# A change to a kernel

A Trainium2 kernel in raw Bass. Each change is traced through the code before it is run; then its result is given, and at the end why.

## The inputs

From the reference program:

~~~python
kernel_name = 'mk_rec_standalone_d1_rec_r8_07e430'
~~~

The reference program's inputs, by name, type and shape:

~~~text
r_dense_x: float32 [2048, 13]
r_sparse_idx: int32 [2048, 26, 4]
L0_rec_emb_tables: float32 [26, 12500, 64]
L0_rec_bot_W0: float32 [512, 13]
L0_rec_bot_b0: float32 [512]
L0_rec_bot_W1: float32 [256, 512]
L0_rec_bot_b1: float32 [256]
L0_rec_bot_W2: float32 [64, 256]
L0_rec_bot_b2: float32 [64]
L0_rec_top_W0: float32 [512, 415]
L0_rec_top_b0: float32 [512]
L0_rec_top_W1: float32 [256, 512]
L0_rec_top_b1: float32 [256]
L0_rec_top_W2: float32 [1, 256]
L0_rec_top_b2: float32 [1]
~~~

## The kernel

This version passes the check below.

~~~python
from contextlib import ExitStack
import concourse.bass as bass
from concourse import mybir
F32 = mybir.dt.float32
BF16 = mybir.dt.bfloat16
F16 = mybir.dt.float16
I32 = mybir.dt.int32
ALU = mybir.AluOpType
ACT = mybir.ActivationFunctionType
AX = mybir.AxisListType
P = 128
Q = 32
MOST_KEPT = 6
CHUNKS = 98
HALF = CHUNKS // 2
EIGHT = 8
SPANS = ((2, 6), (3, 6), (3, 4), (3, 6), (3, 6), (2, 6))
MASK_RING = 8
AHEAD = 5
FETCH_RING = 8
SUMS_RING = 4
PIECES = 3
PART = 7
RAW_RING = 4
SHARES = (3, 3, 8, 8, 8, 8, 3, 3, 1, 3, 3, 3)
SUMS_AT = (1, 0, 1, 1, 1, 1, 5, 1, 0, 1, 1, 0)
STAGES = len(SHARES)
ACT_SAMPLES, DVE_SAMPLES = (0, 1, 2, 3), ()
US_HEAD, US_PAIR, US_SPLIT, US_STEP, US_DENSE, US_MARGIN = 6.0, 10.1, 21.0, 6.3, 22.0, 25.0
def dlrm_kernel(nc, dense, sparse_idx, kept_idx, emb, kept_rows, bw0, bb0, bw1, bb1, bw2, bb2, tw0x, tw0z, tb0, tw1, tb1,
                tw2, tb2, split_rows, out):
    dense_in, samples = dense.shape
    _, tables, lookups = sparse_idx.shape
    rows_per_table = emb.shape[1]
    dim = emb.shape[2]
    groups = samples // P
    lanes = P
    vectors = tables + 1
    assert 2 * dim == P and vectors <= Q and CHUNKS * P >= rows_per_table
    assert sum(size for size, _ in SPANS) == groups and SPANS[0][1] == MOST_KEPT
    h1, h2 = bw0.shape[1], bw1.shape[2]
    t1, t2 = tw0x.shape[1], tw1.shape[2]
    kb1, kb2, kt1, kt2 = h1 // P, h2 // P, t1 // P, t2 // P
    assert kb1 == kt1 == 4 and kb2 == kt2 == 2
    column_sets = -(-vectors // 4)
    columns = 4 * column_sets
    most_fetched = tables - min(kept for _, kept in SPANS)
    first_kept = tables - MOST_KEPT
    octets = [range(0, 8), range(8, tables // 2)]
    turns = 4
    fours = lanes // turns // 4
    per_group = most_fetched * lookups
    lookups_block = lookups * EIGHT
    blocks = P // lookups_block
    assert lookups_block == 32 and blocks == 4
    mask_columns = HALF * EIGHT
    widest = max(size for size, _ in SPANS)
    assert widest <= 3
    spans, span_of, kept_of, uses, steps = [], {}, [], [], []
    for s, (size, kept) in enumerate(SPANS):
        span = range(len(span_of), len(span_of) + size)
        spans.append(span)
        kept_of.append(kept)
        for g in span:
            span_of[g] = s
        for u in range(MOST_KEPT - kept, MOST_KEPT):
            for h in range(2):
                for g in span:
                    steps.append((len(uses), h, g))
            uses.append((s, u))
    half_end = [max(i for i, (m, h, g) in enumerate(steps) if 2 * m + h == k) + 1 for k in range(2 * len(uses))]
    uses_done = [sum(kept_of[:s + 1]) for s in range(len(spans))]
    units = blocks * len(steps)
    block_at = {}
    for i, (m, h, g) in enumerate(steps):
        for j in range(blocks):
            block_at[m, h, blocks * (g - spans[uses[m][0]][0]) + j] = blocks * i + j
    fetches = [(g, k) for g in range(groups) for k in range((tables - kept_of[span_of[g]]) // 2)]
    fetch_end = [sum(1 for f in fetches if f[0] <= g) for g in range(groups)]
    span_units = [blocks * 2 * kept * size for size, kept in SPANS] + [0]
    units_before = [span_units[0]]
    for g in range(groups):
        s = span_of[g]
        done, size = g - spans[s][0], len(spans[s])
        for stage in range(STAGES):
            part = done * sum(SHARES) + sum(SHARES[:stage + 1])
            units_before.append(sum(span_units[:s + 1]) + span_units[s + 1] * part // (size * sum(SHARES)))
    assert units_before[-1] == units and HALF % PART == 0
    first_halves = 2 * MOST_KEPT
    units_per_half = blocks * SPANS[0][0]
    parts = HALF // PART
    def units_after_stage(g, stage):
        return units_before[g * STAGES + stage + 1]
    def z_samples(g, samples, other):
        samples = samples if span_of[g] < len(spans) - 1 else samples[:2] or other[:2]
        return [(r, q) for r in samples for q in range(4)]
    def spread(g, stage, work, spare=0):
        begin, end = units_before[g * STAGES + stage], units_after_stage(g, stage)
        parts = max(1, end - begin - spare)
        for n in range(parts):
            last = end if n == parts - 1 else begin + n + 1
            yield range(begin + n, min(begin + n + 1, end)), work[len(work) * n // parts:len(work) * (n + 1) // parts], \
                range(begin + n + 1, last)
    landed_at_stage = []
    at = US_HEAD + 2 * US_PAIR + US_SPLIT * first_halves
    for g in range(groups):
        at = max(at, US_HEAD + US_PAIR * (fetch_end[g] - 3))
        for stage in range(STAGES):
            landed = int((at - US_HEAD - US_MARGIN) / US_PAIR)
            needed = fetch_end[g] - (tables - kept_of[span_of[g]]) // 2 + len(octets[0]) if stage == 0 else fetch_end[g]
            before = landed_at_stage[-1] if landed_at_stage else int((at - US_HEAD - US_MARGIN) / US_PAIR)
            landed_at_stage.append(min(max(min(landed, before + SUMS_AT[stage]), needed, before), len(fetches)))
            at += US_DENSE / STAGES
            at += US_STEP / blocks * (units_before[g * STAGES + stage + 1] - units_before[g * STAGES + stage])
    emb_rows = emb.rearrange("t r d -> (t r) d")
    idx_by_lane = sparse_idx.rearrange("(g p) t l -> p g (t l)", p=P)
    with ExitStack() as ctx:
        def sb(name, shape, dt=F32):
            return ctx.enter_context(nc.sbuf_tensor(name, shape, dt))
        def ps(name, shape):
            return ctx.enter_context(nc.psum_tensor(name, shape, F32))
        def sem(name):
            return ctx.enter_context(nc.semaphore(name))
        row_ids = sb("row_ids", [P, groups, per_group], I32)
        base_int = sb("base_int", [P, most_fetched, lookups], I32)
        table_base = sb("table_base", [P, per_group])
        fetched = sb("fetched", [P, FETCH_RING, 2, lookups, dim])
        sums = sb("sums", [P, SUMS_RING, most_fetched // 2, 2, dim])
        identity = sb("identity", [P, P])
        identity_16 = sb("identity_16", [P, P], BF16)
        kept_int = sb("kept_int", [P, MOST_KEPT, groups * blocks], I32)
        part_and_count = sb("part_and_count", [P, max(MOST_KEPT * groups * blocks, mask_columns)], I32)
        kept_part = part_and_count[:, 0:MOST_KEPT * groups * blocks].rearrange("p (t n) -> p t n", t=MOST_KEPT)
        count_int = part_and_count[:, 0:mask_columns]
        kept_lo = sb("kept_lo", [P, MOST_KEPT, groups * blocks])
        kept_code = sb("kept_code", [P, 2, MOST_KEPT, groups * blocks])
        lane_int = sb("lane_int", [P, 1], I32)
        lane_eighth = sb("lane_eighth", [P, 1])
        ramp = sb("ramp", [P, mask_columns], F16)
        lo_mask = sb("lo_mask", [P, 2, widest * blocks, P], BF16)
        code_mask = sb("code_mask", [P, MASK_RING, mask_columns], BF16)
        counts = sb("counts", [P, 2, HALF, lanes], BF16)
        table = sb("table", [P, 2, HALF, PIECES * dim], BF16)
        kept_raw = sb("kept_raw", [P, 2, widest, PIECES * dim])
        kept_sums = sb("kept_sums", [P, 2, widest, MOST_KEPT, dim])
        corner = sb("corner", [P, samples + h1])
        dense_sb = corner[96:96 + dense_in + 1, 0:samples]
        bw0_sb = corner[96:96 + dense_in + 1, samples:samples + h1]
        tw0x_sb = corner[0:dim + 1, 0:t1]
        x_sb = corner[0:dim + 1, t1:t1 + lanes]
        y = corner[0:1, t1 + lanes:t1 + 3 * lanes].rearrange("a (n p) -> a n p", n=2)
        vec = sb("vec", [P, lanes // 2, Q])
        raw = vec.rearrange("p a b -> p (a b)")[:, 0:RAW_RING * PART * dim].rearrange("p (n c d) -> p n c d", n=RAW_RING, d=dim)
        z = sb("z", [P, column_sets, lanes])
        bw1_sb = sb("bw1_sb", [P, kb1, h2])
        bb1_sb = sb("bb1_sb", [P, kb2])
        bw2_sb = sb("bw2_sb", [P, kb2, dim])
        bb2_sb = sb("bb2_sb", [dim, 1])
        bh1 = sb("bh1", [P, kb1, lanes])
        bh2 = sb("bh2", [P, kb2, lanes])
        tw0z_sb = sb("tw0z_sb", [P, column_sets, t1])
        tw1_sb = sb("tw1_sb", [P, kt1, t2])
        tb1_sb = sb("tb1_sb", [P, kt2])
        tw2_sb = sb("tw2_sb", [P, kt2, 1])
        tb2_sb = sb("tb2_sb", [1, 1])
        th1 = sb("th1", [P, kt1, lanes])
        th2 = sb("th2", [P, kt2, lanes])
        count_ps = ps("count_ps", [P, 4, 512])
        kept_ps = ps("kept_ps", [P, 2, 512])
        work_ps = ps("work_ps", [P, 8, P])
        idx_first = sem("idx_first")
        idx_rest = sem("idx_rest")
        kept_idx_in = sem("kept_idx_in")
        bot_loaded = sem("bot_loaded")
        top_loaded = sem("top_loaded")
        base_made = sem("base_made")
        ramp_made = sem("ramp_made")
        ramp_placed = sem("ramp_placed")
        codes_made = sem("codes_made")
        identity_made = sem("identity_made")
        consts_set = sem("consts_set")
        ids_ready = sem("ids_ready")
        gathered = [sem(f"gathered{k}") for k in range(FETCH_RING)]
        summed = sem("summed")
        raw_in = [sem(f"raw_in{n}") for n in range(RAW_RING)]
        high_made = sem("high_made")
        high_placed = sem("high_placed")
        rest_made = sem("rest_made")
        mid_made = sem("mid_made")
        mid_placed = sem("mid_placed")
        low_made = sem("low_made")
        split_out = [sem(f"split_out{n}") for n in range(2)]
        table_in = [sem(f"table_in{n}") for n in range(2)]
        masks_made = sem("masks_made")
        counted = sem("counted")
        low_copied = sem("low_copied")
        high_copied = sem("high_copied")
        multiplied = sem("multiplied")
        kept_copied = sem("kept_copied")
        kept_added = sem("kept_added")
        turned = sem("turned")
        placed_low = sem("placed_low")
        placed_high = sem("placed_high")
        z_done = sem("z_done")
        z_copied_act = sem("z_copied_act")
        z_copied_dve = sem("z_copied_dve")
        top1_done = sem("top1_done")
        top1_relu = sem("top1_relu")
        top2_done = sem("top2_done")
        top2_relu = sem("top2_relu")
        top3_done = sem("top3_done")
        y_ready = sem("y_ready")
        bot1_done = sem("bot1_done")
        bot1_relu = sem("bot1_relu")
        bot2_done = sem("bot2_done")
        bot2_relu = sem("bot2_relu")
        bot3_done = sem("bot3_done")
        x_ready = sem("x_ready")
        stored = [sem(f"stored{n}") for n in range(2)]
        block = ctx.enter_context(nc.Block())
        def z_bank(g, turn):
            if span_of[g] < len(spans) - 1:
                return work_ps
            banks = (count_ps[:, 0:2, :], count_ps[:, 2:4, :], kept_ps[:, :, :])[turn % 3]
            return banks.rearrange("p a (b c) -> p (a b) c", c=P)
        def z_from(bank, r, q):
            return bank[r * Q:(r + 1) * Q, :, r * Q + q:r * Q + columns:4].rearrange("p (h n) j -> p j h n", h=2)
        def counts_to(v, begin, end):
            i, j = divmod(v, blocks)
            first = EIGHT * (4 * j + begin)
            return counts[:, i % 2, :, first:first + EIGHT * (end - begin)].rearrange("p c (q b) -> p q c b", b=EIGHT)
        def counts_from(begin, end):
            return count_ps[:, begin:end, 0:mask_columns].rearrange("p q (c b) -> p q c b", b=EIGHT)
        def kept_out(at):
            return kept_ps[:, at // 2, at % 2 * PIECES * dim:(at % 2 + 1) * PIECES * dim]
        def part_of(b, piece):
            k, j = divmod(b, parts)
            return table[:, k % 2, j * PART:(j + 1) * PART, piece * dim:(piece + 1) * dim]
        def beside(b, n):
            return work_ps[:, 4 * n:4 * n + 4, :].rearrange("p a b -> p (a b)")[:, 0:PART * dim].rearrange("p (c d) -> p c d", d=dim)
        def z_to(turn, r, q):
            by_sample = z[q * Q:(q + 1) * Q, :, :].rearrange("p s (h t n r) -> p s h t n r", h=2, t=turns, n=4)
            return by_sample[:, :, :, turn, :, r]
        @block.sync
        def _(sp):
            def load_part(b):
                k, j = divmod(b, parts)
                if b >= RAW_RING:
                    sp.wait_ge(low_made, b - RAW_RING + 1)
                sp.dma_start(raw[:, b % RAW_RING, :, :],
                             kept_rows[:, k // 2, k % 2 * HALF + j * PART:k % 2 * HALF + (j + 1) * PART, :]
                             ).then_inc(raw_in[b % RAW_RING], 16)
            def load_half(k):
                s, u = uses[k // 2]
                sp.wait_ge(multiplied, half_end[k - 2])
                sp.dma_start(table[:, k % 2, :, :].rearrange("p c d -> p (c d)"), split_rows[2 * u + k % 2]
                             ).then_inc(table_in[k % 2], 16)
            sp.dma_start(row_ids[:, 0, :], idx_by_lane[:, 0, 0:per_group]).then_inc(idx_first, 16)
            sp.dma_start(kept_int[:, :, :], kept_idx).then_inc(kept_idx_in, 16)
            for b in range(RAW_RING):
                load_part(b)
            sp.dma_start(row_ids[:, 1:groups, :], idx_by_lane[:, 1:groups, 0:per_group]).then_inc(idx_rest, 16)
            for b in range(RAW_RING, first_halves * parts):
                load_part(b)
                if b == 3 * parts:
                    sp.dma_start(tw0x_sb[0:dim, :], tw0x).then_inc(top_loaded, 16)
                    sp.dma_start(tw0x_sb[dim:dim + 1, :], tb0.rearrange("(a n) -> a n", a=1)).then_inc(top_loaded, 16)
                    sp.dma_start(tw0z_sb[:, :, :], tw0z).then_inc(top_loaded, 16)
                    sp.dma_start(tw1_sb[:, :, :], tw1).then_inc(top_loaded, 16)
                    sp.dma_start(tb1_sb[:, :], tb1).then_inc(top_loaded, 16)
                    sp.dma_start(tw2_sb[:, :, :], tw2).then_inc(top_loaded, 16)
                    sp.dma_start(tb2_sb[:, :], tb2.rearrange("(a n) -> a n", a=1)).then_inc(top_loaded, 16)
            for n in range(2):
                sp.wait_ge(split_out[n], 16 * MOST_KEPT)
            for k in range(first_halves, 2 * len(uses)):
                load_half(k)
            for n in range(2):
                sp.wait_ge(stored[n], 16 * groups // 2)
        @block.gpsimd
        def _(pool):
            pool.iota(base_int[:, :, :], pattern=[[rows_per_table, most_fetched], [0, lookups]], base=0,
                      channel_multiplier=0).then_inc(base_made, 1)
            pool.iota(count_int, pattern=[[1, mask_columns]], base=0, channel_multiplier=0).then_inc(ramp_made, 1)
            pool.iota(lane_int[:, :], pattern=[[0, 1]], base=0, channel_multiplier=1).then_inc(ramp_made, 1)
            pool.memset(identity[:, :], 0.0).then_inc(identity_made, 1)
            pool.wait_ge(identity_made, 1)
            pool.affine_select(out=identity[:, :], in_=identity[:, :], compare_op=ALU.not_equal, fill=1.0, base=0,
                               pattern=[[-1, P]], channel_multiplier=1).then_inc(identity_made, 1)
            pool.wait_ge(ids_ready, 1)
            for n, (g, k) in enumerate(fetches):
                if n == fetch_end[0]:
                    pool.wait_ge(ids_ready, 2)
                if n >= FETCH_RING:
                    pool.wait_ge(summed, n - FETCH_RING + 1)
                for t in range(2):
                    for l in range(lookups):
                        column = (2 * k + t) * lookups + l
                        pool.indirect_dma_start(
                            out=fetched[:, n % FETCH_RING, t, l, :], out_offset=None, in_=emb_rows,
                            in_offset=bass.IndirectOffsetOnAxis(ap=row_ids[:, g, column:column + 1], axis=0),
                        ).then_inc(gathered[n % FETCH_RING], 16)
        @block.scalar
        def _(act):
            act.dma_start(bw0_sb[1:dense_in + 1, :], bw0).then_inc(bot_loaded, 16)
            act.dma_start(bw0_sb[0:1, :], bb0.rearrange("(a n) -> a n", a=1)).then_inc(bot_loaded, 16)
            act.dma_start(dense_sb[1:dense_in + 1, :], dense).then_inc(bot_loaded, 16)
            act.dma_start(bw1_sb[:, :, :], bw1).then_inc(bot_loaded, 16)
            act.dma_start(bb1_sb[:, :], bb1).then_inc(bot_loaded, 16)
            act.dma_start(bw2_sb[:, :, :], bw2).then_inc(bot_loaded, 16)
            act.dma_start(bb2_sb[:, :], bb2).then_inc(bot_loaded, 16)
            def copy_counts(v):
                i, r = divmod(v, blocks)
                act.wait_ge(counted, v + 1)
                if r == 0 and i >= 2:
                    act.wait_ge(multiplied, i - 1)
                act.activation(counts_to(v, 0, 2), counts_from(0, 2),
                               ACT.Copy).then_inc(low_copied, 1)
            def make_high(b):
                k = b // parts
                if b % parts == 0 and k >= 2:
                    act.wait_ge(multiplied, half_end[k - 2])
                    act.wait_ge(split_out[k % 2], 16 * (k // 2))
                act.wait_ge(raw_in[b % RAW_RING], 16 * (b // RAW_RING + 1))
                act.activation(part_of(b, 0), raw[:, b % RAW_RING, :, :], ACT.Copy).then_inc(high_made, 1)
            def make_mid(b):
                act.wait_ge(rest_made, b + 1)
                act.activation(part_of(b, 1), raw[:, b % RAW_RING, :, :], ACT.Copy).then_inc(mid_made, 1)
            def split_parts(k, begin, end):
                for j in range(begin, end):
                    make_high(parts * k + j)
                    if j > 0:
                        make_mid(parts * k + j - 1)
                if end == parts:
                    make_mid(parts * (k + 1) - 1)
            def store_half(k):
                act.wait_ge(low_made, parts * (k + 1))
                act.dma_start(split_rows[k], table[:, k % 2, :, :].rearrange("p c d -> p (c d)")).then_inc(split_out[k % 2], 16)
            def kept_units(begin, end):
                for unit in range(begin, end):
                    i, r = divmod(unit, blocks)
                    m, h, g = steps[i]
                    s, u = uses[m]
                    if i + 1 < len(steps):
                        copy_counts(blocks * (i + 1) + r)
                    if r == blocks - 1 and h == 1 and g == spans[s][-1]:
                        act.wait_ge(multiplied, i + 1)
                        if m >= 2:
                            act.wait_ge(kept_added, m - 1)
                        for n in range(0, len(spans[s]), 2):
                            size = min(2, len(spans[s]) - n)
                            last = act.activation(kept_raw[:, m % 2, n:n + size, :].rearrange("p g d -> p (g d)"),
                                                  kept_ps[:, n // 2, 0:size * PIECES * dim], ACT.Copy)
                        last.then_inc(kept_copied, 1)
            def beside_stage(g, stage, work, of_group):
                begin, end = units_before[g * STAGES + stage], units_after_stage(g, stage)
                first = begin + 1 if end - begin > 1 else begin
                kept_units(begin, first)
                work(of_group)
                kept_units(first, end)
            def place_low(g, n):
                octet = octets[n]
                at = slice(1 + octet[0], 1 + octet[-1] + 1)
                act.wait_ge(turned, 2 * g + n + 1)
                for unit_range, halves, _ in spread(g, n, (0, 1)):
                    for half in halves:
                        last = act.activation(vec[half * dim:(half + 1) * dim, :, at],
                                              work_ps[0:dim, 0:len(octet), half * dim:(half + 1) * dim].rearrange("p k b -> p b k"),
                                              ACT.Copy)
                    if 1 in halves:
                        last.then_inc(placed_low, 1)
                    kept_units(unit_range.start, unit_range.stop)
            def copy_z(g, turn):
                for n, (unit_range, copies, rest) in enumerate(spread(g, 2 + turn, z_samples(g, ACT_SAMPLES, DVE_SAMPLES), spare=1)):
                    kept_units(unit_range.start, unit_range.stop)
                    if n == 0:
                        act.wait_ge(z_done, turns * g + turn + 1)
                    for r, q in copies:
                        last = act.activation(z_to(turn, r, q), z_from(z_bank(g, turn), r, q), ACT.Copy)
                last.then_inc(z_copied_act, 1)
                kept_units(rest.start, rest.stop)
            def relu_top1(g):
                act.wait_ge(top1_done, g + 1)
                act.activation(th1[:, :, :], work_ps[:, 0:4, :], ACT.Relu).then_inc(top1_relu, 1)
            def relu_top2(g):
                act.wait_ge(top2_done, g + 1)
                for m in range(kt2):
                    last = act.activation(th2[:, m, :], work_ps[:, 4 + m, :], ACT.Relu, bias=tb1_sb[:, m:m + 1])
                last.then_inc(top2_relu, 1)
            def relu_bottom1(g):
                act.wait_ge(bot1_done, g + 1)
                act.activation(bh1[:, :, :], work_ps[:, 0:4, :], ACT.Relu).then_inc(bot1_relu, 1)
            def relu_bottom2(g):
                act.wait_ge(bot2_done, g + 1)
                for m in range(kb2):
                    last = act.activation(bh2[:, m, :], work_ps[:, 4 + m, :], ACT.Relu, bias=bb1_sb[:, m:m + 1])
                last.then_inc(bot2_relu, 1)
            def make_x(g):
                act.wait_ge(bot3_done, g + 1)
                act.activation(x_sb[0:dim, :], work_ps[0:dim, 6, :], ACT.Relu, bias=bb2_sb[:, 0:1])
                for half in range(2):
                    last = act.activation(vec[half * dim:(half + 1) * dim, :, 0],
                                          work_ps[0:dim, 6, half * dim:(half + 1) * dim], ACT.Relu, bias=bb2_sb[:, 0:1])
                last.then_inc(x_ready, 1)
            def finish(g):
                act.wait_ge(top3_done, g + 1)
                if g >= 2:
                    act.wait_ge(stored[g % 2], 16 * (g // 2))
                act.activation(y[0:1, g % 2, :], work_ps[0:1, 7, :], ACT.Sigmoid,
                               bias=tb2_sb[0:1, 0:1]).then_inc(y_ready, 1)
                act.wait_ge(y_ready, g + 1)
                act.dma_start(out[g * P:(g + 1) * P, :].rearrange("n a -> a n"), y[0:1, g % 2, :]).then_inc(stored[g % 2], 16)
            split_parts(0, 0, parts)
            for v in range(blocks):
                copy_counts(v)
            for unit in range(units_before[0]):
                k, r = divmod(unit, units_per_half)
                kept_units(unit, unit + 1)
                if r == 0:
                    store_half(k)
                if k + 1 < first_halves:
                    split_parts(k + 1, parts * r // units_per_half, parts * (r + 1) // units_per_half)
            act.wait_ge(bot_loaded, 16 * 7)
            relu_bottom1(0)
            relu_bottom2(0)
            make_x(0)
            act.wait_ge(top_loaded, 16 * 7)
            for g in range(groups):
                place_low(g, 0)
                place_low(g, 1)
                for turn in range(turns):
                    copy_z(g, turn)
                beside_stage(g, 6, relu_top1, g)
                beside_stage(g, 7, relu_top2, g)
                beside_stage(g, 8, finish, g)
                if g + 1 < groups:
                    beside_stage(g, 9, relu_bottom1, g + 1)
                    beside_stage(g, 10, relu_bottom2, g + 1)
                    beside_stage(g, 11, make_x, g + 1)
        @block.vector
        def _(dve):
            def make_masks(begin, end):
                for v in range(begin, end):
                    i, j = divmod(v, blocks)
                    m, h, g = steps[i]
                    s, u = uses[m]
                    at, slot = blocks * g + j, blocks * (g - spans[s][0]) + j
                    if v >= MASK_RING:
                        dve.wait_ge(counted, v - MASK_RING + 1)
                    if h == 0:
                        if (m - 2, 1, slot) in block_at:
                            dve.wait_ge(counted, block_at[m - 2, 1, slot] + 1)
                        dve.tensor_scalar(lo_mask[:, m % 2, slot, :], ramp[:, 0:P], kept_lo[:, u, at:at + 1], None,
                                          ALU.is_equal)
                    dve.tensor_scalar(code_mask[:, v % MASK_RING, :], ramp[:, :], kept_code[:, h, u, at:at + 1], None,
                                      ALU.is_equal).then_inc(masks_made, 1)
            def copy_counts(v):
                i, r = divmod(v, blocks)
                dve.wait_ge(counted, v + 1)
                if r == 0 and i >= 2:
                    dve.wait_ge(multiplied, i - 1)
                dve.tensor_copy(counts_to(v, 2, 4), counts_from(2, 4)).then_inc(high_copied, 1)
            def sum_lookups(begin, end):
                for n in range(begin, end):
                    g, k = fetches[n]
                    if g >= SUMS_RING and k == 0:
                        dve.wait_ge(turned, 2 * (g - SUMS_RING) + 2)
                    dve.wait_ge(gathered[n % FETCH_RING], 16 * 2 * lookups * (n // FETCH_RING + 1))
                    dve.tensor_reduce(sums[:, g % SUMS_RING, k, :, :],
                                      fetched[:, n % FETCH_RING, :, :, :].rearrange("p t l d -> p t d l"),
                                      AX.X, ALU.add).then_inc(summed, 1)
            def make_rest(b):
                dve.wait_ge(high_placed, b + 1)
                dve.tensor_tensor(raw[:, b % RAW_RING, :, :], raw[:, b % RAW_RING, :, :], beside(b, 0),
                                  ALU.subtract).then_inc(rest_made, 1)
            def make_low(b):
                dve.wait_ge(mid_placed, b + 1)
                dve.tensor_tensor(part_of(b, 2), raw[:, b % RAW_RING, :, :], beside(b, 1), ALU.subtract).then_inc(low_made, 1)
            def split_parts(k, begin, end):
                for j in range(begin, end):
                    make_rest(parts * k + j)
                    if j > 0:
                        make_low(parts * k + j - 1)
                if end == parts:
                    make_low(parts * (k + 1) - 1)
            def add_pieces(m):
                s, u = uses[m]
                dve.wait_ge(kept_copied, m + 1)
                dve.tensor_reduce(kept_sums[:, s % 2, 0:len(spans[s]), u, :],
                                  kept_raw[:, m % 2, 0:len(spans[s]), :].rearrange("p g (n d) -> p g d n", n=PIECES),
                                  AX.X, ALU.add).then_inc(kept_added, 1)
            def kept_units(begin, end):
                for unit in range(begin, end):
                    i, r = divmod(unit, blocks)
                    if i + 1 < len(steps):
                        copy_counts(unit + blocks)
                    if unit + blocks + AHEAD < blocks * len(steps):
                        make_masks(unit + blocks + AHEAD, unit + blocks + AHEAD + 1)
                    m, h, g = steps[i]
                    if r == blocks - 1 and h == 1 and g == spans[uses[m][0]][-1]:
                        add_pieces(m)
            def place_high(g, n):
                octet = octets[n]
                at = slice(1 + tables // 2 + octet[0], 1 + tables // 2 + octet[-1] + 1)
                dve.wait_ge(turned, 2 * g + n + 1)
                for unit_range, halves, _ in spread(g, n, (0, 1)):
                    for half in halves:
                        last = dve.tensor_copy(vec[half * dim:(half + 1) * dim, :, at],
                                               work_ps[dim:P, 0:len(octet), half * dim:(half + 1) * dim].rearrange("p k b -> p b k"))
                    if 1 in halves:
                        last.then_inc(placed_high, 1)
                    kept_units(unit_range.start, unit_range.stop)
            def copy_z(g, turn):
                for n, (unit_range, copies, rest) in enumerate(spread(g, 2 + turn, z_samples(g, DVE_SAMPLES, ACT_SAMPLES[::-1]), spare=1)):
                    kept_units(unit_range.start, unit_range.stop)
                    if n == 0 and copies:
                        dve.wait_ge(z_done, turns * g + turn + 1)
                    for r, q in copies:
                        last = dve.tensor_copy(z_to(turn, r, q), z_from(z_bank(g, turn), r, q))
                if copies:
                    last.then_inc(z_copied_dve, 1)
                kept_units(rest.start, rest.stop)
            dve.wait_ge(base_made, 1)
            dve.tensor_copy(table_base[:, :], base_int[:, :, :].rearrange("p t l -> p (t l)")).then_inc(base_made, 1)
            dve.wait_ge(base_made, 2)
            dve.wait_ge(idx_first, 16)
            dve.tensor_tensor(row_ids[:, 0, :], row_ids[:, 0, :], table_base[:, :], ALU.add).then_inc(ids_ready, 1)
            dve.wait_ge(ramp_made, 2)
            dve.tensor_copy(ramp[:, :], count_int).then_inc(ramp_placed, 1)
            dve.wait_ge(identity_made, 2)
            dve.tensor_copy(identity_16[:, :], identity[:, :]).then_inc(identity_made, 1)
            dve.wait_ge(ramp_placed, 1)
            dve.wait_ge(kept_idx_in, 16)
            dve.tensor_scalar(kept_part, kept_int[:, :, :], P - 1, None, ALU.bitwise_and).then_inc(codes_made, 1)
            dve.tensor_scalar(lane_int[:, :], lane_int[:, :], 2, EIGHT - 1, ALU.logical_shift_right,
                              ALU.bitwise_and).then_inc(codes_made, 1)
            dve.wait_ge(codes_made, 2)
            dve.tensor_copy(kept_lo[:, :, :], kept_part).then_inc(codes_made, 1)
            dve.tensor_copy(lane_eighth[:, :], lane_int[:, :]).then_inc(codes_made, 1)
            dve.wait_ge(codes_made, 4)
            dve.tensor_scalar(kept_part, kept_int[:, :, :], 7, 3, ALU.logical_shift_right,
                              ALU.logical_shift_left).then_inc(codes_made, 1)
            dve.wait_ge(codes_made, 5)
            dve.tensor_scalar(kept_code[:, 0, :, :], kept_part, lane_eighth[:, 0:1], None,
                              ALU.add).then_inc(codes_made, 1)
            dve.tensor_scalar(kept_code[:, 1, :, :], kept_part, lane_eighth[:, 0:1], float(-mask_columns),
                              ALU.add, ALU.add).then_inc(codes_made, 1)
            dve.wait_ge(codes_made, 7)
            dve.wait_ge(ramp_placed, 1)
            make_masks(0, blocks + AHEAD - 1)
            dve.wait_ge(idx_rest, 16)
            dve.tensor_tensor(row_ids[:, 1:groups, :], row_ids[:, 1:groups, :],
                              table_base[:, :].unsqueeze(1).to_broadcast([P, groups - 1, per_group]),
                              ALU.add).then_inc(ids_ready, 1)
            dve.memset(dense_sb[0:1, :], 1.0)
            dve.memset(x_sb[dim:dim + 1, :], 1.0).then_inc(consts_set, 1)
            split_parts(0, 0, parts)
            for v in range(blocks):
                copy_counts(v)
            make_masks(blocks + AHEAD - 1, blocks + AHEAD)
            summed_to = 0
            for unit in range(units_before[0]):
                k, r = divmod(unit, units_per_half)
                kept_units(unit, unit + 1)
                if k + 1 < first_halves:
                    split_parts(k + 1, parts * r // units_per_half, parts * (r + 1) // units_per_half)
                due = max(summed_to, int(((unit + 1) * US_SPLIT / units_per_half + US_SPLIT - US_MARGIN) / US_PAIR))
                sum_lookups(summed_to, due)
                summed_to = due
            dve.memset(vec[:, :, vectors:Q], 0.0).then_inc(consts_set, 1)
            for g in range(groups):
                for stage in range(STAGES):
                    due = landed_at_stage[g * STAGES + stage]
                    if due > summed_to:
                        sum_lookups(summed_to, due)
                        summed_to = due
                    if stage < 2:
                        place_high(g, stage)
                    elif stage < 6:
                        copy_z(g, stage - 2)
                    else:
                        kept_units(units_before[g * STAGES + stage], units_after_stage(g, stage))
        @block.tensor
        def _(pe):
            def count_block(v):
                i, j = divmod(v, blocks)
                m, h, g = steps[i]
                slot = blocks * (g - spans[uses[m][0]][0]) + j
                pe.wait_ge(masks_made, v + 1)
                if v > 0:
                    pe.wait_ge(low_copied, v)
                    pe.wait_ge(high_copied, v)
                for q in range(4):
                    rows = slice(q * Q, (q + 1) * Q)
                    last = pe.matmul(count_ps[:, q, 0:mask_columns], lo_mask[rows, m % 2, slot, :],
                                     code_mask[rows, v % MASK_RING, :], start=True, stop=True)
                last.then_inc(counted, 1)
            def multiply(i, r):
                m, h, g = steps[i]
                k, s = 2 * m + h, uses[m][0]
                at = g - spans[s][0]
                if r == 0:
                    pe.wait_ge(low_copied, blocks * (i + 1))
                    pe.wait_ge(high_copied, blocks * (i + 1))
                    if s == 0:
                        pe.wait_ge(low_made, parts * (k + 1))
                    elif at == 0:
                        pe.wait_ge(table_in[k % 2], 16 * ((k - first_halves) // 2 + 1))
                    if at == 0 and h == 0 and m > 0:
                        pe.wait_ge(kept_copied, m)
                for c in range(HALF * r // blocks, HALF * (r + 1) // blocks):
                    last = pe.matmul(kept_out(at), counts[:, i % 2, c, :], table[:, k % 2, c, :],
                                     start=(at % 2 == 0 and h == 0 and c == 0),
                                     stop=(h == 1 and c == HALF - 1), skip_group_check=True)
                if r == blocks - 1:
                    last.then_inc(multiplied, 1)
            def place_high(b):
                pe.wait_ge(high_made, b + 1)
                if b > 0:
                    pe.wait_ge(rest_made, b)
                pe.matmul(beside(b, 0), identity_16[:, :], part_of(b, 0), start=True, stop=True).then_inc(high_placed, 1)
            def place_mid(b):
                pe.wait_ge(mid_made, b + 1)
                if b > 0:
                    pe.wait_ge(low_made, b)
                pe.matmul(beside(b, 1), identity_16[:, :], part_of(b, 1), start=True, stop=True).then_inc(mid_placed, 1)
            def split_parts(k, begin, end):
                for j in range(begin, end):
                    place_high(parts * k + j)
                    if j > 0:
                        place_mid(parts * k + j - 1)
                if end == parts:
                    place_mid(parts * (k + 1) - 1)
            def kept_units(begin, end):
                for unit in range(begin, end):
                    i, r = divmod(unit, blocks)
                    if i + 1 < len(steps):
                        count_block(blocks * (i + 1) + r)
                    multiply(i, r)
            def after_stage(g, stage):
                kept_units(units_before[g * STAGES + stage], units_after_stage(g, stage))
            def transposes(g, n):
                s = span_of[g]
                fetched_pairs = (tables - kept_of[s]) // 2
                if n == 0:
                    pe.wait_ge(x_ready, g + 1)
                if n == 1:
                    pe.wait_ge(placed_low, 2 * g + 1)
                    pe.wait_ge(placed_high, 2 * g + 1)
                    pe.wait_ge(kept_added, uses_done[s])
                pe.wait_ge(summed, fetch_end[g] - fetched_pairs + min(octets[n][-1] + 1, fetched_pairs))
                for k in octets[n]:
                    if k < fetched_pairs:
                        rows = sums[:, g % SUMS_RING, k, :, :]
                    else:
                        u = 2 * k - first_kept
                        rows = kept_sums[:, s % 2, g - spans[s][0], u:u + 2, :]
                    last = pe.transpose(work_ps[:, k - octets[n][0], :], rows.rearrange("p t d -> p (t d)"), identity[:, :])
                last.then_inc(turned, 1)
            def gram(g, turn):
                last_span = span_of[g] == len(spans) - 1
                if turn == 0:
                    pe.wait_ge(placed_low, 2 * g + 2)
                    pe.wait_ge(placed_high, 2 * g + 2)
                elif not last_span:
                    pe.wait_ge(z_copied_act, turns * g + turn)
                elif turn == turns - 1:
                    pe.wait_ge(z_copied_act, turns * g + 1)
                    pe.wait_ge(z_copied_dve, turns * (g - spans[-1][0]) + 1)
                for n in range(4):
                    for half in range(2):
                        b = 4 * (turn * 4 + n)
                        four = vec[half * dim:(half + 1) * dim, b:b + 4, :]
                        last = pe.matmul(z_bank(g, turn)[:, 4 * half + n, :].rearrange("p (b j) -> p b j", b=4)[:, :, 0:columns],
                                         four.rearrange("p b i -> p (b i)"), four[:, :, 0:columns], start=True, stop=True)
                last.then_inc(z_done, 1)
            def top1(g):
                if span_of[g] < len(spans) - 1:
                    pe.wait_ge(z_copied_act, turns * (g + 1))
                for m in range(kt1):
                    pe.matmul(work_ps[:, m, :], tw0x_sb[:, m * P:(m + 1) * P], x_sb[:, :], start=(m == 0), stop=False,
                              skip_group_check=True)
                if span_of[g] == len(spans) - 1:
                    pe.wait_ge(z_copied_act, turns * (g + 1))
                    pe.wait_ge(z_copied_dve, turns * (g - spans[-1][0] + 1))
                for m in range(kt1):
                    for c in range(column_sets):
                        last = pe.matmul(work_ps[:, m, :], tw0z_sb[:, c, m * P:(m + 1) * P], z[:, c, :],
                                         start=False, stop=(c == column_sets - 1), skip_group_check=True)
                last.then_inc(top1_done, 1)
            def top2(g):
                pe.wait_ge(top1_relu, g + 1)
                for m in range(kt2):
                    for k in range(kt1):
                        last = pe.matmul(work_ps[:, 4 + m, :], tw1_sb[:, k, m * P:(m + 1) * P], th1[:, k, :],
                                         start=(k == 0), stop=(k == kt1 - 1))
                last.then_inc(top2_done, 1)
            def top3(g):
                pe.wait_ge(top2_relu, g + 1)
                for k in range(kt2):
                    last = pe.matmul(work_ps[0:1, 7, :], tw2_sb[:, k, :], th2[:, k, :], start=(k == 0), stop=(k == kt2 - 1))
                last.then_inc(top3_done, 1)
            def bottom1(g):
                for m in range(kb1):
                    last = pe.matmul(work_ps[:, m, :], bw0_sb[:, m * P:(m + 1) * P], dense_sb[:, g * P:(g + 1) * P],
                                     start=True, stop=True)
                last.then_inc(bot1_done, 1)
            def bottom2(g):
                pe.wait_ge(bot1_relu, g + 1)
                if g > 0:
                    pe.wait_ge(y_ready, g)
                for m in range(kb2):
                    for k in range(kb1):
                        last = pe.matmul(work_ps[:, 4 + m, :], bw1_sb[:, k, m * P:(m + 1) * P], bh1[:, k, :],
                                         start=(k == 0), stop=(k == kb1 - 1))
                last.then_inc(bot2_done, 1)
            def bottom3(g):
                pe.wait_ge(bot2_relu, g + 1)
                for k in range(kb2):
                    last = pe.matmul(work_ps[0:dim, 6, :], bw2_sb[:, k, :], bh2[:, k, :],
                                     start=(k == 0), stop=(k == kb2 - 1))
                last.then_inc(bot3_done, 1)
            pe.wait_ge(identity_made, 3)
            split_parts(0, 0, parts)
            for v in range(blocks):
                count_block(v)
            for unit in range(units_before[0]):
                k, r = divmod(unit, units_per_half)
                kept_units(unit, unit + 1)
                if k + 1 < first_halves:
                    split_parts(k + 1, parts * r // units_per_half, parts * (r + 1) // units_per_half)
            pe.wait_ge(low_made, parts * first_halves)
            pe.wait_ge(bot_loaded, 16 * 7)
            pe.wait_ge(consts_set, 2)
            bottom1(0)
            bottom2(0)
            bottom3(0)
            pe.wait_ge(identity_made, 2)
            pe.wait_ge(top_loaded, 16 * 7)
            for g in range(groups):
                transposes(g, 0)
                after_stage(g, 0)
                transposes(g, 1)
                after_stage(g, 1)
                for turn in range(turns):
                    gram(g, turn)
                    after_stage(g, 2 + turn)
                top1(g)
                after_stage(g, 6)
                top2(g)
                after_stage(g, 7)
                top3(g)
                after_stage(g, 8)
                if g + 1 < groups:
                    bottom1(g + 1)
                    after_stage(g, 9)
                    bottom2(g + 1)
                    after_stage(g, 10)
                    bottom3(g + 1)
                    after_stage(g, 11)
def kernel(r_dense_x, r_sparse_idx, L0_rec_emb_tables, L0_rec_bot_W0, L0_rec_bot_b0, L0_rec_bot_W1, L0_rec_bot_b1,
           L0_rec_bot_W2, L0_rec_bot_b2, L0_rec_top_W0, L0_rec_top_b0, L0_rec_top_W1, L0_rec_top_b1, L0_rec_top_W2,
           L0_rec_top_b2):
    import numpy as np
    import concourse.bacc as bacc
    from concourse.bass_utils import run_bass_kernel_spmd
    samples, tables, lookups = r_sparse_idx.shape
    dim = L0_rec_emb_tables.shape[2]
    vectors = tables + 1
    def transposed(w):
        w = np.asarray(w)
        return w.T.reshape(w.shape[1] // P, P, w.shape[0]).transpose(1, 0, 2)
    def by_partition(b):
        return np.asarray(b).reshape(-1, P).T
    top_w0 = np.asarray(L0_rec_top_W0)
    top_w0z = np.zeros((P, -(-vectors // 4), top_w0.shape[0]), top_w0.dtype)
    j, i = np.tril_indices(vectors, k=-1)
    slot = np.array([0] + [1 + t // 2 + tables // 2 * (t % 2) for t in range(tables)])
    top_w0z[Q * (slot[j] % 4) + slot[i], slot[j] // 4, :] = top_w0[:, dim:].T
    emb = np.asarray(L0_rec_emb_tables)
    kept_rows = np.zeros((MOST_KEPT, CHUNKS * P, dim), emb.dtype)
    kept_rows[:, :emb.shape[1]] = emb[tables - MOST_KEPT:]
    arrays = {
        "dense": np.asarray(r_dense_x).T,
        "sparse_idx": np.asarray(r_sparse_idx),
        "kept_idx": np.asarray(r_sparse_idx)[:, tables - MOST_KEPT:].transpose(0, 2, 1).reshape(-1, P, MOST_KEPT).transpose(1, 2, 0),
        "emb": emb,
        "kept_rows": kept_rows.reshape(MOST_KEPT, CHUNKS, P, dim).transpose(2, 0, 1, 3),
        "bw0": np.asarray(L0_rec_bot_W0).T,
        "bb0": np.asarray(L0_rec_bot_b0),
        "bw1": transposed(L0_rec_bot_W1),
        "bb1": by_partition(L0_rec_bot_b1),
        "bw2": transposed(L0_rec_bot_W2),
        "bb2": np.asarray(L0_rec_bot_b2).reshape(-1, 1),
        "tw0x": top_w0[:, :dim].T,
        "tw0z": top_w0z,
        "tb0": np.asarray(L0_rec_top_b0),
        "tw1": transposed(L0_rec_top_W1),
        "tb1": by_partition(L0_rec_top_b1),
        "tw2": transposed(L0_rec_top_W2),
        "tb2": np.asarray(L0_rec_top_b2),
    }
    arrays = {f"in_{name}": np.ascontiguousarray(a) for name, a in arrays.items()}
    nc = bacc.Bacc("TRN2", target_bir_lowering=False, num_devices=1)
    args = [nc.dram_tensor(name, a.shape, mybir.dt.from_np(a.dtype), kind="ExternalInput").ap() for name, a in arrays.items()]
    out = nc.dram_tensor("out_y", (samples, 1), F32, kind="ExternalOutput").ap()
    split_rows = nc.dram_tensor("split_rows", (2 * MOST_KEPT, P, HALF * PIECES * dim), BF16, kind="Internal").ap()
    dlrm_kernel(nc, *args, split_rows, out)
    return run_bass_kernel_spmd(nc, [arrays], core_ids=[0]).results[0]["out_y"]
~~~

## The check

Each version is built for the chip and then run in the instruction-level simulator with its race detector on. The run must end, and the outputs must be finite and agree with the reference within bounds. A version can fail by a data race, a semaphore race, a deadlock, NaN or inf, wrong values, a read of memory that it has not written, or a refusal by the build. The simulator fills memory that was never written with NaN and refuses most reads of bytes that still belong to an earlier tile. The race detector takes semaphore waits and drains, with what follows from them, as order. Queue order serves between TensorE's matmuls and transposes, except in the row-tile case below; on another engine it does not order a compute instruction's write after an earlier compute instruction's read, whatever the distance. It also counts as data races, when nothing orders them, two engines on one PSUM bank and 32-partition quadrant, reads included; two matmuls from different row tiles of one tiling mode into one bank and quadrant; and two Pool instructions in which different Q7 cores both read or both write the same 16 partitions, the cores being counted from each operand's start partition. A wait on an engine's compute instruction covers its earlier compute instructions. Most reads of SBUF or PSUM bytes last written under another tensor's name are refused, padding included.

## Change 1, to the kernel above

~~~diff
--- before.py
+++ after.py
@@ -16,6 +16,7 @@
 EIGHT = 8
 SPANS = ((2, 6), (3, 6), (3, 4), (3, 6), (3, 6), (2, 6))
 MASK_RING = 8
+ACT_CHUNKS, SPLIT_ACT_CHUNKS = 27, 35
 AHEAD = 5
 FETCH_RING = 8
 SUMS_RING = 4
@@ -227,10 +228,11 @@
             return bank[r * Q:(r + 1) * Q, :, r * Q + q:r * Q + columns:4].rearrange("p (h n) j -> p j h n", h=2)
         def counts_to(v, begin, end):
             i, j = divmod(v, blocks)
-            first = EIGHT * (4 * j + begin)
-            return counts[:, i % 2, :, first:first + EIGHT * (end - begin)].rearrange("p c (q b) -> p q c b", b=EIGHT)
+            return counts[:, i % 2, begin:end, 4 * EIGHT * j:4 * EIGHT * (j + 1)].rearrange("p c (q b) -> p q c b", b=EIGHT)
         def counts_from(begin, end):
-            return count_ps[:, begin:end, 0:mask_columns].rearrange("p q (c b) -> p q c b", b=EIGHT)
+            return count_ps[:, :, EIGHT * begin:EIGHT * end].rearrange("p q (c b) -> p q c b", b=EIGHT)
+        def act_chunks(v):
+            return SPLIT_ACT_CHUNKS if v < units_before[0] else ACT_CHUNKS
         def kept_out(at):
             return kept_ps[:, at // 2, at % 2 * PIECES * dim:(at % 2 + 1) * PIECES * dim]
         def part_of(b, piece):
@@ -313,7 +315,7 @@
                 act.wait_ge(counted, v + 1)
                 if r == 0 and i >= 2:
                     act.wait_ge(multiplied, i - 1)
-                act.activation(counts_to(v, 0, 2), counts_from(0, 2),
+                act.activation(counts_to(v, 0, act_chunks(v)), counts_from(0, act_chunks(v)),
                                ACT.Copy).then_inc(low_copied, 1)
             def make_high(b):
                 k = b // parts
@@ -458,7 +460,7 @@
                 dve.wait_ge(counted, v + 1)
                 if r == 0 and i >= 2:
                     dve.wait_ge(multiplied, i - 1)
-                dve.tensor_copy(counts_to(v, 2, 4), counts_from(2, 4)).then_inc(high_copied, 1)
+                dve.tensor_copy(counts_to(v, act_chunks(v), HALF), counts_from(act_chunks(v), HALF)).then_inc(high_copied, 1)
             def sum_lookups(begin, end):
                 for n in range(begin, end):
                     g, k = fetches[n]
~~~

### Trace

1. The diff, in order.
 - Hunk 1 adds `ACT_CHUNKS, SPLIT_ACT_CHUNKS = 27, 35`.
 - Hunk 2 changes `counts_to(v, begin, end)` and `counts_from(begin, end)`. `begin:end` now selects chunks (the HALF = 49 axis) instead of the four q banks. It also adds `act_chunks(v)`. Buffers: `counts` (SBUF, BF16), `count_ps` (PSUM).
 - Hunk 3: ACT copies chunks 0 to `act_chunks(v)` and still increments `low_copied`.
 - Hunk 4: DVE copies chunks `act_chunks(v)` to 49 and still increments `high_copied`. No wait is added or removed.

2. Names and constants. `units_before[0]` is `span_units[0]` = 4·2·6·2 = 96, set before either engine block is traced. For v = 0..95 the split is 35 and 14 chunks. For v ≥ 96 it is 27 and 22. Both engines call the same function of v, so the two halves meet at one boundary: 35+14 = 49 and 27+22 = 49.

3. Do the copies still put every count where `multiply` reads it? Take v = 0, j = 0. The destination is `counts[:, 0, 0:35, 0:32]`, viewed as p q c b with element steps 8, 128, 1. The source is `count_ps[:, :, 0:280]`, viewed with steps 512, 8, 1. Element (q, c, b) goes to lane 8q + b of chunk c, where the old form had 8(4j+q)+b. For v = 97, i = 24 and j = 1: lanes 32..63, chunks 0..26 on ACT and 27..48 on DVE, parity 0. For the last j = 3, lanes are 96..127. The mapping is unchanged, with no hole and no overlap.

4. Operand rules. Each view has the partition dimension plus three free dimensions, as many as the old views. The PSUM side is an fp32 read starting at column 0, 216 or 280, at 4-byte multiples. The SBUF writes are BF16 at even byte addresses. Free sizes are 4·35·8 = 1120 or fewer, and columns end at 392 of 512. No refusal appears here.

5. Who may touch `count_ps` together? It is `[P, 4, 512]` F32, so each q index fills 2 KiB, one bank. Previously ACT read `count_ps[:, 0:2, ...]` and DVE `count_ps[:, 2:4, ...]`, which are separate banks. Now `count_ps[:, :, EIGHT * begin:EIGHT * end]` names all four banks for both engines, over all 128 partitions. For v = 0, ACT reads columns 0..279 and DVE columns 280..391 of each of banks 0..3. Columns are disjoint, yet every bank and quadrant is common. The Trainium skill's PSUM page states that ScalarE and VectorE reads in one bank × quadrant collide even at disjoint columns, and that the hardware does not arbitrate.

6. Is there an order between the two copies of one v? ACT does `act.wait_ge(counted, v + 1)` and then the activation. DVE does `dve.wait_ge(counted, v + 1)` and then the tensor_copy. At v = 0 both become ready at counted = 1. ACT's preceding work is `make_mid(6)`; DVE's is `make_low(6)`, which waits for `mid_placed` 7. That orders DVE after ACT's mid activation, but not after ACT's copy, which is later. Only TensorE waits for `low_copied` and `high_copied`. At i ≥ 2 with r = 0, both wait on `multiplied` ≥ i − 1, again the same event. For v = 97, both wait for counted 98. No path joins copy v on ACT to copy v on DVE.

7. Is the order across v sound? `count_block(v + 1)` waits for `low_copied` and `high_copied` ≥ v + 1, so TensorE overwrites the banks only after both reads, and copies of v and v+1 are ordered through `counted`. The conflict is thus between the pair of one v, repeated in every block.

8. `counts` writes. ACT and DVE write disjoint chunk ranges of SBUF, where no bank rule applies. `multiply(i, 0)` waits for both counts to reach 4(i+1), so the parts are all written. Reuse of parity i % 2 waits for `multiplied` ≥ i − 1, which covers step i − 2. This closes.

9. Last span: `z_bank` reuses `count_ps`. The final `multiply` has waited for all copies before `gram` is issued, so nothing new arises there. Wait and increment totals are unchanged, so no deadlock follows.

10. Weighing: values, coverage, legality and liveness hold. The unordered reads of the same four banks and quadrants by ScalarE and VectorE at v = 0 are certain on every schedule, since no wait separates them, and the check counts reads against reads. The forecast is a data race by PSUM bank conflict on `count_ps`.

Verdict before the run: it fails with a data race (chance of passing: 3 in 100).

### Result

The version failed with a data race.

~~~text
PsumBankConflict: PSUM bank conflict (core 0): Activation READ(count_ps) and the earlier DVE READ(count_ps) both use PSUM bank 0, partitions 0-31, and nothing orders them: the earlier instruction is DVE instruction #45 and engine Activation is only synchronized with DVE instructions through #43.
Prior Instruction I-8048 : DVE TensorCopy wait:S[counted]>=1 out=[dt.bfloat16@counts_set+4480:[[12544, 128], [8, 4], [128, 14], [1, 8]]] in=[dt.float32@count_ps_set+280:[[2048, 128], [512, 4], [1, 112]]]  update:S[high_copied]++1
Current Instruction I-4459 : ACT Activation wait:S[counted]>=1 out=[dt.bfloat16@counts_set:[[12544, 128], [8, 4], [128, 35], [1, 8]]] in=[dt.float32@count_ps_set:[[2048, 128], [512, 4], [1, 280]], 0, 1, 0] func=ActivationFunctionType.Copy  update:S[low_copied]++1
~~~

## Trying a fix

Steps 5 and 6 found it: Activation reads columns 0 to 279 and DVE instruction #45 columns 280 to 391 of bank 0, partitions 0-31. Both wait only for `counted` >= 1; the DVE order known to Activation ends at #43. One copy must wait for the other.

~~~diff
--- before.py
+++ after.py
@@ -461,4 +461,5 @@
                 if r == 0 and i >= 2:
                     dve.wait_ge(multiplied, i - 1)
+                dve.wait_ge(low_copied, v + 1)
                 dve.tensor_copy(counts_to(v, act_chunks(v), HALF), counts_from(act_chunks(v), HALF)).then_inc(high_copied, 1)
             def sum_lookups(begin, end):
~~~

DVE now starts copy v after ACT finished it, in all four banks; ACT's copy v + 1 already follows DVE's copy v through `high_copied`, `count_block` and `counted`. The next `low_copied` increment follows the counted one, so no semaphore race. The risk is deadlock, yet nothing ACT does before copy v needs DVE work placed after copy v. The chunk shares stay, and no buffer grows. A pass is likely unless the first report hid another fault. Chance of passing: 93 in 100.

The patched version passed the check.

The run confirms that the added wait closes the race and brings no deadlock; the patched version was not run on a chip. It cures the fault and keeps the chunk shares, but gives up the overlap of the two copies of one block. "One copy must wait for the other" is too strong: reads of different banks would also do. A wait on `high_copied` in ACT's `copy_counts` is another place, untested.

## Why change 1 failed

The deciding rule comes from the stated check and from the Trainium skill's PSUM page: two engines on one bank and 32-partition quadrant conflict, even as two reads at disjoint columns. Before the change, `counts_from(0, 2)` on ACT and `counts_from(2, 4)` on DVE kept the copies in different banks, so they needed no order between them.

A chip would be harmed where the copies overlap, which their shared wait invites: the page reports `PSUM_COLLISION`, status 1004, and mostly wrong data for colliding readers. The failing version is not run on a chip.

The trace in hindsight. The forecast was right, and steps 5 and 6 decided it. The destination offset 4480 = 35 · 128 in the first result agrees with step 3's mapping. That result does not test steps 7 to 9, on reuse across v, the `counts` buffer and the last span; their waits hold when read against the code. The patched version keeps those waits and the mapping and passed the whole check, though with one more wait in it.

To carry over. When a copy out of PSUM shared by ScalarE and VectorE is re-split along another axis, list the banks and quadrants each engine then reads; disjoint columns do not separate them, so either the banks or quadrants must differ or a wait must order the two.
